# A change to a kernel

A Trainium2 kernel in Tile. Each change is traced through the code before it is run; then its result is given, and at the end why.

## The reference

~~~python
import numpy as np
import jax
import jax.numpy as jnp
def _softmax(x, axis=-1):
    return jax.nn.softmax(x, axis=axis)
def _gelu(x):
    return jax.nn.gelu(x, approximate=True)
def _silu(x):
    return jax.nn.silu(x)
def _sigmoid(x):
    return jax.nn.sigmoid(x)
def _layernorm(x, axis=-1, eps=1e-05):
    m = jnp.mean(x, axis=axis, keepdims=True)
    v = jnp.var(x, axis=axis, keepdims=True)
    return (x - m) / jnp.sqrt(v + eps)
def _scatter_add(tgt, idx, src, axis=0):
    return tgt.at[idx].add(src)
def _segment_sum(src, seg, n):
    return jax.ops.segment_sum(src, seg, n)
kernel_name = 'mk_seq_postln_d1_jaxref_r4_66ff6c'
def setup_inputs(seed: int=0):
    np.random.seed(seed)
    _w = jnp.asarray
    def _L0_attn_setup():
        import jax, jax.numpy as jnp
        import numpy as np
        HID = 512
        H = 16
        QLR = 384
        KVLR = 128
        DN = 128
        DR = 64
        DV = 128
        DQ = DN + DR
        B = 2
        S = 512
        THETA = 10000.0
        EPS = 1e-06
        def rms_norm(x, w, eps=EPS):
            x32 = x.astype(jnp.float32)
            var = jnp.mean(x32 * x32, axis=-1, keepdims=True)
            return (w * (x32 * jax.lax.rsqrt(var + eps))).astype(x.dtype)
        def rotate_half(x):
            x1, x2 = jnp.split(x, 2, axis=-1)
            return jnp.concatenate((-x2, x1), axis=-1)
        def rope_tables(seq_len, dim, base=THETA):
            inv_freq = 1.0 / base ** (jnp.arange(0, dim, 2, dtype=jnp.float32) / dim)
            t = jnp.arange(seq_len, dtype=jnp.float32)
            freqs = jnp.outer(t, inv_freq)
            emb = jnp.concatenate((freqs, freqs), -1)
            return (jnp.cos(emb), jnp.sin(emb))
        key = jax.random.key(seed)
        ks = jax.random.split(key, 8)
        sd = lambda fan_in: 1.0 / np.sqrt(fan_in)
        return {'hidden_states': jax.random.normal(ks[0], (B, S, HID), jnp.float32), 'w_qa': jax.random.normal(ks[1], (QLR, HID), jnp.float32) * sd(HID), 'q_a_ln_w': jnp.ones((QLR,), jnp.float32), 'w_qb': jax.random.normal(ks[2], (H * DQ, QLR), jnp.float32) * sd(QLR), 'w_kva': jax.random.normal(ks[3], (KVLR + DR, HID), jnp.float32) * sd(HID), 'kv_a_ln_w': jnp.ones((KVLR,), jnp.float32), 'w_kvb': jax.random.normal(ks[4], (H * (DN + DV), KVLR), jnp.float32) * sd(KVLR), 'w_o': jax.random.normal(ks[5], (HID, H * DV), jnp.float32) * sd(H * DV)}
    _L0_attn_in = _L0_attn_setup()
    def _L0_ffn_setup():
        import jax, jax.numpy as jnp
        import numpy as np
        key = jax.random.key(seed)
        k1, k2, k3, k4 = jax.random.split(key, 4)
        B, S, D_IN, D_OUT = (4, 1024, 512, 512)
        x = jax.random.normal(k1, (B, S, D_IN), dtype=jnp.float32)
        weight = jax.random.normal(k2, (D_OUT, D_IN), dtype=jnp.float32) * 0.02
        scale_weight = jax.random.uniform(k3, (D_OUT,), dtype=jnp.float32, minval=0.5, maxval=1.5)
        bias = jax.random.normal(k4, (D_OUT,), dtype=jnp.float32) * 0.02
        return {'x': x, 'weight': weight, 'scale_weight': scale_weight, 'bias': bias}
    _L0_ffn_in = _L0_ffn_setup()
    _d = {'L0_attn_hidden_states': _L0_attn_in['hidden_states'], 'L0_attn_w_qa': _L0_attn_in['w_qa'], 'L0_attn_q_a_ln_w': _L0_attn_in['q_a_ln_w'], 'L0_attn_w_qb': _L0_attn_in['w_qb'], 'L0_attn_w_kva': _L0_attn_in['w_kva'], 'L0_attn_kv_a_ln_w': _L0_attn_in['kv_a_ln_w'], 'L0_attn_w_kvb': _L0_attn_in['w_kvb'], 'L0_attn_w_o': _L0_attn_in['w_o'], 'L0_ffn_weight': _L0_ffn_in['weight'], 'L0_ffn_scale_weight': _L0_ffn_in['scale_weight'], 'L0_ffn_bias': _L0_ffn_in['bias']}
    _x0 = _d['L0_attn_hidden_states']
    _d['L0_attn_hidden_states'] = jax.random.normal(jax.random.fold_in(jax.random.key(seed), 1), (1, 2048, 512), dtype=_x0.dtype)
    del _x0
    return _d
def reference(L0_attn_hidden_states, L0_attn_w_qa, L0_attn_q_a_ln_w, L0_attn_w_qb, L0_attn_w_kva, L0_attn_kv_a_ln_w, L0_attn_w_kvb, L0_attn_w_o, L0_ffn_weight, L0_ffn_scale_weight, L0_ffn_bias):
    def _L0_attn_ref(hidden_states, w_qa, q_a_ln_w, w_qb, w_kva, kv_a_ln_w, w_kvb, w_o):
        import jax, jax.numpy as jnp
        import numpy as np
        HID = 512
        H = 16
        QLR = 384
        KVLR = 128
        DN = 128
        DR = 64
        DV = 128
        DQ = DN + DR
        B = 2
        S = 512
        THETA = 10000.0
        EPS = 1e-06
        def rms_norm(x, w, eps=EPS):
            x32 = x.astype(jnp.float32)
            var = jnp.mean(x32 * x32, axis=-1, keepdims=True)
            return (w * (x32 * jax.lax.rsqrt(var + eps))).astype(x.dtype)
        def rotate_half(x):
            x1, x2 = jnp.split(x, 2, axis=-1)
            return jnp.concatenate((-x2, x1), axis=-1)
        def rope_tables(seq_len, dim, base=THETA):
            inv_freq = 1.0 / base ** (jnp.arange(0, dim, 2, dtype=jnp.float32) / dim)
            t = jnp.arange(seq_len, dtype=jnp.float32)
            freqs = jnp.outer(t, inv_freq)
            emb = jnp.concatenate((freqs, freqs), -1)
            return (jnp.cos(emb), jnp.sin(emb))
        b, s, _ = hidden_states.shape
        scale = DQ ** (-0.5)
        cos, sin = rope_tables(s, DR)
        cq = rms_norm(hidden_states @ w_qa.T, q_a_ln_w)
        q = (cq @ w_qb.T).reshape(b, s, H, DQ).transpose(0, 2, 1, 3)
        q_nope, q_pe = (q[..., :DN], q[..., DN:])
        q_pe = q_pe * cos + rotate_half(q_pe) * sin
        ckv = hidden_states @ w_kva.T
        k_pe = ckv[..., KVLR:].reshape(b, s, 1, DR).transpose(0, 2, 1, 3)
        k_pe = k_pe * cos + rotate_half(k_pe) * sin
        ckv_l = rms_norm(ckv[..., :KVLR], kv_a_ln_w)
        kv = (ckv_l @ w_kvb.T).reshape(b, s, H, DN + DV).transpose(0, 2, 1, 3)
        k_nope, v = (kv[..., :DN], kv[..., DN:])
        q_full = jnp.concatenate([q_nope, q_pe], axis=-1)
        k_full = jnp.concatenate([k_nope, jnp.broadcast_to(k_pe, (b, H, s, DR))], axis=-1)
        scores = jnp.einsum('bhqd,bhkd->bhqk', q_full, k_full) * scale
        causal = jnp.triu(jnp.ones((s, s), dtype=bool), k=1)
        scores = jnp.where(causal, -jnp.inf, scores)
        attn = jax.nn.softmax(scores.astype(jnp.float32), axis=-1).astype(q_full.dtype)
        out = jnp.einsum('bhqk,bhkd->bhqd', attn, v)
        out = out.transpose(0, 2, 1, 3).reshape(b, s, H * DV)
        return out @ w_o.T
    def _L0_ffn_ref(x, weight, scale_weight, bias):
        import jax, jax.numpy as jnp
        import numpy as np
        w = weight * scale_weight[:, None]
        out = jnp.einsum('bsi,oi->bso', x, w) + bias
        return out
    x = L0_attn_hidden_states
    x = _layernorm(x + _L0_attn_ref(x, L0_attn_w_qa, L0_attn_q_a_ln_w, L0_attn_w_qb, L0_attn_w_kva, L0_attn_kv_a_ln_w, L0_attn_w_kvb, L0_attn_w_o), axis=-1)
    x = _layernorm(x + _L0_ffn_ref(x, L0_ffn_weight, L0_ffn_scale_weight, L0_ffn_bias), axis=-1)
    return x
_drawn_inputs = setup_inputs
def setup_inputs(seed=0):
    import zlib
    import numpy as np
    out = dict(_drawn_inputs(seed))
    spreads = {'L0_attn_q_a_ln_w': (1.0, 0.6), 'L0_attn_kv_a_ln_w': (1.0, 0.2)}
    factors = {'L0_ffn_bias': 3.389}
    for name, (base, spread) in spreads.items():
        noise = np.random.default_rng([zlib.crc32(name.encode()), seed]).standard_normal(out[name].shape)
        drawn = base * np.exp(spread * noise) if base else spread * noise
        out[name] = jnp.asarray(drawn.astype(out[name].dtype))
    for name, factor in factors.items():
        out[name] = (out[name] * factor).astype(out[name].dtype)
    return out
~~~

## The kernel

This version passes the check below. Parts that the changes do not touch are left out, as marked.

~~~python
import math
from contextlib import ExitStack
import concourse.bass as bass
import concourse.tile as tile
from concourse import mybir
from concourse._compat import with_exitstack
from concourse.masks import make_identity
F16 = mybir.dt.float16
BF16 = mybir.dt.bfloat16
F32 = mybir.dt.float32
F32R = mybir.dt.float32r
AF = mybir.ActivationFunctionType
ALU = mybir.AluOpType
AX = mybir.AxisListType
PSUM = bass.MemoryType.PSUM
DRAM = bass.MemoryType.DRAM
P = 128
S = 2048
HID = 512
H = 16
LT = 3
KT = 4
NB = 4
QB = 512
NPAIR = H // 2
SM_SCALE = 192 ** -0.5
V_UP = 1024.0
# ... lines 28 to 41 left out
def mla_block(ctx: ExitStack, tc: tile.TileContext, a, out):
    nc = tc.nc
    dram = ctx.enter_context(tc.tile_pool(name="dram", bufs=1, space=DRAM))
    const = ctx.enter_context(tc.tile_pool(name="const", bufs=1))
    small = ctx.enter_context(tc.tile_pool(name="small", bufs=6))
    def move(queue, dst, src):
        queue.dma_start(dst.bitcast(F32), src.bitcast(F32))
    def split(ps, h, l, scale=None):
        if scale is None:
            nc.scalar.activation(h, ps, AF.Copy)
            nc.vector.tensor_tensor(l, ps, h.bitcast(F32), ALU.subtract)
        else:
            nc.scalar.activation(h, ps, AF.Copy, scale=scale)
            nc.vector.scalar_tensor_tensor(l, ps, scale, h.bitcast(F32), ALU.mult, ALU.subtract)
    cq_d = [dram.tile([P, 2, LT, QB], F32R, name=f"cq_d{b}") for b in range(NB)]
# ... lines 57 to 63 stand in the diff
    nc.vector.tensor_copy(identb, ident)
    maskb = const.tile([P, P], BF16, name="maskb")
    nc.gpsimd.dma_start(maskb, a["mask"])
    ones = const.tile([P, 1], F32, name="ones")
    nc.vector.memset(ones, 1.0)
    nhalf = const.tile([P, 4], F32, name="nhalf")
    nc.vector.memset(nhalf, -0.5)
    qln = const.tile([P, LT], F32, name="qln")
    nc.scalar.dma_start(qln, a["qln"])
    kvln = const.tile([P, 1], F32, name="kvln")
    nc.scalar.dma_start(kvln, a["kvln"])
# ... lines 75 to 151 stand in the diff
                for x_, w_ in ((xh, wkv[0]), (xh, wkv[1]), (xl, wkv[0])):
                    nc.tensor.matmul(ps[:, :256], x_[:, kt, cols], w_[:, kt, :], start=n == 0, stop=n == 11)
                    n += 1
# ... lines 155 to 185 stand in the diff
                    nc.tensor.matmul(
# ... lines 187 to 224 stand in the diff
                    nc.tensor.matmul(
                        ps, w[:, i, lt, x * P : (x + 1) * P], cq[:, k, lt, :], start=n == 0, stop=n == 8
                    )
                    n += 1
            for k in range(2):
                nc.vector.tensor_tensor(prod[:, k, x, :], ps, cs[:, k ^ x, :], ALU.mult)
            yield
# ... lines 232 to 257 stand in the diff
                    nc.tensor.matmul(
                        ps, w[:, i, lt, j * P : (j + 1) * P], cq[:, k, lt, :], start=n == 0, stop=n == 8
                    )
                    n += 1
            split(ps, qn[:, 0, j, :], qn[:, 1, j, :], kvln)
            if j == 1:
                state["qn", b, p] = qn
            yield
# ... lines 266 to 274 stand in the diff
        pe = state["pe", b, p // 2]
        qh, ql = qn[:, 0, j, qs], qn[:, 1, j, qs]
        qp = pe[:, 2 * (p % 2) + j, qs]
        ops = [(qh, Kn, 0), (qh, Kn, 1), (ql, Kn, 0), (qp, Kp, 0), (qp, Kp, 1)]
        n = 0
        for lhs, K, i in ops:
            nc.tensor.matmul(ps[:, :w], lhs, K[:, i, c0 : c0 + w], start=n == 0, stop=n == 4)
# ... lines 282 to 288 stand in the diff
        nt = len(cks)
# ... lines 290 to 296 stand in the diff
                score(ps[:, ci, :], c0, w, b, p, j, qt, d if 0 <= d < w else None)
            v = ps[:, : len(ck), :w]
            nc.vector.tensor_reduce(neg[:, ti : ti + 1], v, axis=AX.XY, op=ALU.max, negate=True)
            tiles.append((v, ck[0][0], len(ck), w))
        bias = small.tile([P, 1], F32, tag="bias", name="bias")
        if nt == 1:
            nc.vector.tensor_scalar(bias, neg[:, 0:1], r, None, ALU.mult)
        else:
            nc.vector.tensor_scalar(bias, neg[:, 0:1], neg[:, 1:2], r, ALU.min, ALU.mult)
        pr = pool.tile([P, nk], F32, tag="pr", name=f"pr{b}_{p}_{qt}_{j}")
        sums = small.tile([P, 2], F32, tag="sums", name="sums")
        for ti, (v, c0, n, w) in enumerate(tiles):
            nc.scalar.activation(
                pr[:, c0 : c0 + n * w].rearrange("p (a c) -> p a c", a=n),
# ... lines 311 to 313 left out
                scale=r,
                accum_out=sums[:, ti : ti + 1],
            )
        inv = small.tile([P, 1], F32, tag="inv", name="inv")
        if nt == 1:
            nc.vector.tensor_scalar(inv, sums[:, 0:1], 1.0 / P_UP, None, ALU.mult)
# ... lines 320 to 337 stand in the diff
        nc.vector.tensor_reduce(neg, ps[:, :, :nk], axis=AX.X, op=ALU.max, negate=True)
        bias = small.tile([P, 2], F32, tag="bias", name="bias")
        nc.vector.tensor_scalar(bias, neg, r, None, ALU.mult)
        pr = pool.tile([P, 2, nk], F32, tag="pr", name=f"pr{b}_{p}_{qt}")
        sums = small.tile([P, 2], F32, tag="sums", name="sums")
        for j in range(2):
            nc.scalar.activation(
                pr[:, j, :], ps[:, j, :nk], AF.Exp, bias=bias[:, j : j + 1], scale=r, accum_out=sums[:, j : j + 1]
            )
# ... lines 347 to 352 stand in the diff
            nc.scalar.activation(hl[:, j, 0, :], pr[:, j, :], AF.Copy, scale=iv)
            nc.vector.scalar_tensor_tensor(hl[:, j, 1, :], pr[:, j, :], iv, hl[:, j, 0, :], ALU.mult, ALU.subtract)
        nc.sync.dma_start_transpose(
# ... lines 356 to 376 stand in the diff
            try:
                next(fillers[0])
                n -= 1
            except StopIteration:
                fillers.pop(0)
# ... lines 382 to 462 stand in the diff
    def layer_norm(dst, src):
        st = small.tile([P, 6], F32, tag="bn", name="bn")
        nc.vector.bn_stats(st, src)
        mv = small.tile([P, 2], F32, tag="mv", name="mv")
        nc.vector.bn_aggr(mv, st)
# ... lines 468 to 521 stand in the diff
    wqa = np.asarray(i["L0_attn_w_qa"])
    wqb = np.asarray(i["L0_attn_w_qb"]).reshape(H, 192, LT * P)
    wkva = np.asarray(i["L0_attn_w_kva"])
    wkvb = np.asarray(i["L0_attn_w_kvb"]).reshape(H, 256, P)
    wo = np.asarray(i["L0_attn_w_o"])
    d = {}
    d["x"] = x.reshape(S // P, P, HID)
    d["xT"] = x.T.reshape(KT, P, 2 * NB, 256).transpose(2, 1, 0, 3)
    pe = wkva[P:]
    w = np.concatenate([wkva[:P], pe, pe[32:], pe[:32]], 0)
    d["wkv"] = w.T.reshape(KT, P, 256).transpose(1, 0, 2)
# ... lines 533 to 536 left out
    wpe = wqb[:, P:].reshape(4, 4, 2, 32, LT, P)
# ... lines 538 to 549 left out
    csq = np.stack([np.tile(cos.T, (4, 1)), np.tile(sin.T, (4, 1))], 1)
    d["csq"] = csq.reshape(P, 2, NB, QB).transpose(2, 0, 1, 3)
    csk = np.stack([np.concatenate([cos, cos], 1), np.concatenate([-sin, sin], 1)], 1)
    d["csk"] = csk.reshape(2 * NB, 2, P, 2, 64).transpose(0, 2, 1, 3, 4)
    d["mask"] = np.triu(np.full((P, P), NEG, f32), 1)
    return {k: np.ascontiguousarray(v) for k, v in d.items()}
def kernel(**inputs):
    import concourse.bacc as bacc
    from concourse.bass_utils import run_bass_kernel_spmd
    arrays = _layout(inputs)
    nc = bacc.Bacc("TRN2", target_bir_lowering=False, num_devices=1)
    args = {
        k: nc.dram_tensor(f"in_{k}_dram", v.shape, mybir.dt.from_np(v.dtype), kind="ExternalInput").ap()
# ... lines 563 to 569 stand in the diff
~~~

## The check

Each version is built for the chip and then run in the instruction-level simulator with its race detector on. The run must end, and the outputs must be finite and agree with the reference within bounds. A version can fail by a data race, a semaphore race, a deadlock, NaN or inf, wrong values, a read of memory that it has not written, or a refusal by the build. The simulator fills memory that was never written with NaN and refuses most reads of bytes that still belong to an earlier tile. Tile gives a tile its slot at its first write; tiles of one tag take their slots in the order in which the code first writes them, while other ready work may be reordered; a deadlock over slots is found when the kernel is built.

## Change 1, to the kernel above

~~~diff
--- before.py
+++ after.py
@@ -57,7 +57,8 @@
     wq_d = [dram.tile([P, 2, LT, 512], F32R, name=f"wq_d{g}") for g in range(4)]
     wpe_d = [dram.tile([P, 2, LT, 256], F32R, name=f"wpe_d{g}") for g in range(4)]
     wvo_d = [dram.tile([P, 2, 2, HID], F32R, name=f"wvo_d{p}") for p in range(NPAIR)]
-    ot_d = [dram.tile([P, H, P], F32, name=f"ot_d{t}") for t in range(S // P)]
+    pe_d = [dram.tile([2, 2, P, QB], F32R, name=f"pe_d{g}") for g in range(2)]
+    ot_d = [[dram.tile([P, 4, 256], F32, name=f"ot_d{b}_{p}") for p in range(NPAIR)] for b in range(NB)]
     ident = const.tile([P, P], F32, name="ident")
     make_identity(nc, ident)
     identb = const.tile([P, P], BF16, name="identb")
@@ -75,77 +76,90 @@
     kvln_o = const.tile([P, 1], F32, name="kvln_o")
     nc.vector.tensor_scalar_mul(kvln_o, kvln, 1.0 / (V_UP * P_UP))
     rq = const.tile([P, S // P], F32, name="rq")
-    ctx_b = ctx.enter_context(ExitStack())
-    kv = ctx_b.enter_context(tc.tile_pool(name="kv", bufs=1))
+    ctx_kv = ctx.enter_context(ExitStack())
+    kv = ctx_kv.enter_context(tc.tile_pool(name="kv", bufs=1))
     Kn = kv.tile([P, 2, S], F32R, name="Kn")
     Kp = kv.tile([P, 2, S], F32R, name="Kp")
     V = [kv.tile([P, 2, 4, P], F16, name=f"V{b}") for b in range(NB)]
-    blk = ctx_b.enter_context(tc.tile_pool(name="blk", bufs=1))
-    ps_s = ctx_b.enter_context(tc.tile_pool(name="ps_s", bufs=3, space=PSUM))
-    ps_m = ctx_b.enter_context(tc.tile_pool(name="ps_m", bufs=2, space=PSUM))
-    ctx_a = ExitStack()
+    blk = ctx.enter_context(tc.tile_pool(name="blk", bufs=2, side="right"))
+    ctx_p = ctx.enter_context(ExitStack())
+    prj = ctx_p.enter_context(tc.tile_pool(name="prj", bufs=1, side="right"))
+    psum = {}
+    ctx_a = ctx.enter_context(ExitStack())
+    psum["m"] = ctx_a.enter_context(tc.tile_pool(name="ps_m0", bufs=4, space=PSUM, side="right"))
+    psum["s"] = ctx_a.enter_context(tc.tile_pool(name="ps_s0", bufs=2, space=PSUM))
     blk0 = ctx_a.enter_context(tc.tile_pool(name="blk0", bufs=2))
     pa = ctx_a.enter_context(tc.tile_pool(name="pa", bufs=1))
     pa2 = ctx_a.enter_context(tc.tile_pool(name="pa2", bufs=2))
-    def load_split(src, shape, name, queue, pieces):
-        h = pa.tile(shape, F32R, name=f"{name}_h")
-        l = pa.tile(shape, F32R, name=f"{name}_l")
-        for i in range(pieces):
-            raw = pa2.tile([P] + list(shape[2:]), F32, tag="wraw", name=f"{name}_raw{i}")
-            queue.dma_start(raw, src[:, i])
-            split(raw, h[:, i], l[:, i])
+    def load_split(src, n, name, queue, step):
+        h = pa.tile([P, KT, n], F32R, name=f"{name}_h")
+        l = pa.tile([P, KT, n], F32R, name=f"{name}_l")
+        for i in range(0, KT, step):
+            raw = pa2.tile([P, step, n], F32, tag="wraw", name=f"{name}_raw{i}", bufs=3)
+            queue.dma_start(raw, src[:, i : i + step])
+            split(raw, h[:, i : i + step], l[:, i : i + step])
         return h, l
-    def weights_q(g):
+    def weights_q(g, direct=None):
         wk = pa.tile([P, 4, P], F32, tag="wk", name=f"wk{g}")
         nc.sync.dma_start(wk, a["wk"][:, 4 * g : 4 * g + 4])
         for lt in range(LT):
             sc = qln[:, lt : lt + 1]
-            raw = pa2.tile([P, 4, P], F32, tag="wraw", name=f"wqb{g}_{lt}")
+            raw = pa2.tile([P, 4, P], F32, tag="wraw", name=f"wqb{g}_{lt}", bufs=3)
             nc.sync.dma_start(raw, a["wqb"][g, :, lt])
-            ps = ps_m.tile([P, 512], F32, tag="m", name=f"ps_wq{g}_{lt}")
+            ps = psum["m"].tile([P, 512], F32, tag="m", name=f"ps_wq{g}_{lt}")
             for j in range(4):
                 nc.tensor.matmul(ps[:, j * P : (j + 1) * P], raw[:, j, :], wk[:, j, :], start=True, stop=True)
             st = pa2.tile([P, 2, 512], F32R, tag="st", name=f"wst{g}_{lt}")
-            split(ps, st[:, 0], st[:, 1], sc)
-            move(nc.gpsimd, wq_d[g][:, :, lt], st)
+            if direct is None:
+                split(ps, st[:, 0], st[:, 1], sc)
+                move(nc.sync, wq_d[g][:, :, lt], st)
+            else:
+                to = direct[0][:, :, lt]
+                split(ps[:, :256], to[:, 0], to[:, 1], sc)
+                split(ps[:, 256:], st[:, 0, 256:], st[:, 1, 256:], sc)
+                move(nc.sync, wq_d[g][:, :, lt, :256], to)
+                move(nc.sync, wq_d[g][:, :, lt, 256:], st[:, :, 256:])
             yield
         for lt in range(LT):
             sc = qln[:, lt : lt + 1]
-            raw = pa2.tile([P, 256], F32, tag="wraw", name=f"rpe{g}_{lt}")
+            raw = pa2.tile([P, 256], F32, tag="wraw", name=f"rpe{g}_{lt}", bufs=3)
             nc.sync.dma_start(raw, a["wpe"][:, lt, g])
-            st = pa2.tile([P, 2, 256], F32R, tag="st", name=f"wpst{g}_{lt}")
-            split(raw, st[:, 0], st[:, 1], sc)
-            move(nc.gpsimd, wpe_d[g][:, :, lt], st)
+            if direct is None:
+                to = pa2.tile([P, 2, 256], F32R, tag="st", name=f"wpst{g}_{lt}")
+            else:
+                to = direct[1][:, :, lt]
+            split(raw, to[:, 0], to[:, 1], sc)
+            move(nc.sync, wpe_d[g][:, :, lt], to)
     def weights_o(h):
         wv = pa.tile([P, P], F32, tag="wv", name=f"wv{h}")
         nc.sync.dma_start(wv, a["wv"][:, h])
-        wo = pa2.tile([P, HID], F32, tag="wraw", name=f"wo{h}")
+        wo = pa2.tile([P, HID], F32, tag="wraw", name=f"wo{h}", bufs=3)
         nc.sync.dma_start(wo, a["wo"][:, h])
-        ps = ps_m.tile([P, 512], F32, tag="m", name=f"ps_wo{h}")
+        ps = psum["m"].tile([P, 512], F32, tag="m", name=f"ps_wo{h}")
         nc.tensor.matmul(ps, wv, wo, start=True, stop=True)
         st = pa2.tile([P, 2, HID], F32R, tag="st", name=f"wost{h}")
         split(ps, st[:, 0], st[:, 1], kvln_o)
-        move(nc.gpsimd, wvo_d[h // 2][:, :, h % 2], st)
+        move(nc.sync, wvo_d[h // 2][:, :, h % 2], st)
         yield
     def rsqrt(dst, ms, n, eps):
         t = small.tile([P, 4], F32, tag="rs", name="rs_t")
         nc.gpsimd.tensor_scalar_add(t[:, :n], ms, eps)
         nc.gpsimd.tensor_tensor(dst, t[:, :n], nhalf[:, :n], ALU.pow)
-    def project_x(hb, wkv, wqa):
+    def project_x(hb, wkv, wqa, direct=None):
         b, o = hb // 2, (hb % 2) * 256
         half = slice(o, o + 256)
-        xh = pa.tile([P, KT, 256], F32R, tag="xh", name=f"xh{hb}")
-        xl = pa.tile([P, KT, 256], F32R, tag="xl", name=f"xl{hb}")
-        for kt in range(KT):
-            xr = pa2.tile([P, 256], F32, tag="xr", name=f"xr{hb}_{kt}")
-            nc.sync.dma_start(xr, a["xT"][hb, :, kt])
-            split(xr, xh[:, kt, :], xl[:, kt, :])
+        xh = pa2.tile([P, KT, 256], F32R, tag="xh", name=f"xh{hb}")
+        xl = pa2.tile([P, KT, 256], F32R, tag="xl", name=f"xl{hb}")
+        for kt in range(0, KT, 2):
+            xr = pa2.tile([P, 2, 256], F32, tag="wraw", name=f"xr{hb}_{kt}", bufs=3)
+            nc.sync.dma_start(xr, a["xT"][hb, :, kt : kt + 2])
+            split(xr, xh[:, kt : kt + 2], xl[:, kt : kt + 2])
         csk = pa.tile([P, 2, 2, 64], F32, tag="csk", name=f"csk{hb}")
         nc.sync.dma_start(csk, a["csk"][hb])
         yield
-        pt = ps_m.tile([P, 2, 2, P], F32, tag="m", name=f"ps_kt{hb}")
+        flip = []
         for i in range(2):
-            ps = ps_m.tile([P, 512], F32, tag="m", name=f"ps_kv{hb}_{i}")
+            ps = psum["m"].tile([P, 512], F32, tag="m", name=f"ps_kv{hb}_{i}")
             cols = slice(i * P, (i + 1) * P)
             n = 0
             for kt in range(KT):
@@ -155,31 +169,27 @@
             junk = pa2.tile([P, P], F32, tag="junk", name="junk")
             ms = small.tile([P, 1], F32, tag="ms", name="ms")
             nc.scalar.activation(junk, ps[:, :P], AF.Square, scale=P ** -0.5, accum_out=ms)
-            rk = small.tile([P, 2], F32, tag="rk", name="rk")
-            rsqrt(rk[:, 0:1], ms, 1, 1e-6)
-            nc.gpsimd.tensor_scalar_mul(rk[:, 1:2], rk[:, 0:1], V_UP)
-            t = 2 * (hb % 2) + i
-            vh, vl = V[b][:, 0, t, :], V[b][:, 1, t, :]
-            nc.scalar.activation(vh, ps[:, :P], AF.Copy, scale=rk[:, 1:2])
-            nc.vector.scalar_tensor_tensor(vl, ps[:, :P], rk[:, 1:2], vh, ALU.mult, ALU.subtract)
-            nk = pa2.tile([P, P], F32, tag="nk", name="nk")
-            nc.vector.tensor_scalar(nk, ps[:, :P], rk[:, 0:1], None, ALU.mult)
             rot = pa2.tile([P, 2, 64], F32, tag="rot", name="rot")
             nc.vector.tensor_tensor(
                 rot, ps[:, P:256].rearrange("p (a d) -> p a d", a=2), csk[:, i], ALU.mult
             )
+            rk = small.tile([P, 2], F32, tag="rk", name="rk")
+            rsqrt(rk[:, 0:1], ms, 1, 1e-6)
+            nk = pa2.tile([P, P], F32, tag="nk", name="nk")
+            nc.vector.tensor_scalar(nk, ps[:, :P], rk[:, 0:1], None, ALU.mult)
             kp = pa2.tile([P, 2, 64], F32, tag="kp", name="kp")
             for d in range(2):
                 nc.gpsimd.tensor_tensor(kp[:, d, :], rot[:, 0, :], rot[:, 1, :], ALU.add)
-            nc.tensor.transpose(pt[:, 0, i, :], nk, ident)
-            nc.tensor.transpose(pt[:, 1, i, :], kp.rearrange("p a d -> p (a d)"), ident)
+            t = 2 * (hb % 2) + i
+            vh, vl = V[b][:, 0, t, :], V[b][:, 1, t, :]
+            nc.scalar.activation(vh, nk, AF.Copy, scale=V_UP)
+            nc.vector.scalar_tensor_tensor(vl, nk, V_UP, vh, ALU.mult, ALU.subtract)
+            flip.append((nk, kp))
+            query_norms()
             yield
-        cols = slice(hb * 256, (hb + 1) * 256)
-        for k_, K in ((0, Kn), (1, Kp)):
-            split(pt[:, k_].rearrange("p a c -> p (a c)"), K[:, 0, cols], K[:, 1, cols])
-        acc = pa.tile([P, 256], F32, tag="acc", name=f"acc{hb}")
+        acc = pa2.tile([P, 256], F32, tag="acc", name=f"acc{hb}")
         for lt in range(LT):
-            ps = ps_m.tile([P, 512], F32, tag="m", name=f"ps_cq{hb}_{lt}")
+            ps = psum["m"].tile([P, 512], F32, tag="m", name=f"ps_cq{hb}_{lt}")
             n = 0
             for kt in range(KT):
                 for w_, x_ in ((wqa[0], xh), (wqa[0], xl), (wqa[1], xh)):
@@ -187,38 +197,54 @@
                         ps[:, :256], w_[:, kt, lt * P : (lt + 1) * P], x_[:, kt, :], start=n == 0, stop=n == 11
                     )
                     n += 1
-            st = pa2.tile([P, 2, 256], F32R, tag="st", name=f"cqst{hb}_{lt}")
-            split(ps[:, :256], st[:, 0], st[:, 1])
-            move(nc.gpsimd, cq_d[b][:, :, lt, half], st)
-            sq = pa2.tile([P, 256], F32, tag="sq", name=f"sq{hb}_{lt}")
-            sq = acc if lt == 0 else sq
+            if direct is None:
+                st = pa2.tile([P, 2, 256], F32R, tag="st", name=f"cqst{hb}_{lt}")
+                split(ps[:, :256], st[:, 0], st[:, 1])
+                move(nc.sync, cq_d[b][:, :, lt, half], st)
+            else:
+                split(ps[:, :256], direct[:, 0, lt, half], direct[:, 1, lt, half])
+            sq = pa2.tile([P, 256], F32, tag="sq", name=f"sq{hb}_{lt}") if lt else acc
             nc.scalar.activation(sq, ps[:, :256], AF.Square, scale=(LT * P) ** -0.5)
             if lt:
                 nc.gpsimd.tensor_tensor(acc, acc, sq, ALU.add)
+            if lt == 1:
+                pt = psum["m"].tile([P, 2, 2, P], F32, tag="m", name=f"ps_kt{hb}")
+                for i, (nk, kp) in enumerate(flip):
+                    nc.tensor.transpose(pt[:, 0, i, :], nk, ident)
+                    nc.tensor.transpose(pt[:, 1, i, :], kp.rearrange("p a d -> p (a d)"), ident)
+                cols = slice(hb * 256, (hb + 1) * 256)
+                for k_, K in ((0, Kn), (1, Kp)):
+                    split(pt[:, k_].rearrange("p a c -> p (a c)"), K[:, 0, cols], K[:, 1, cols])
             yield
-        ps = ps_m.tile([P, 512], F32, tag="m", name=f"ps_rq{hb}")
-        for t in range(2):
-            nc.tensor.matmul(ps[:, t : t + 1], acc[:, t * P : (t + 1) * P], ones, start=True, stop=True)
-        msq = small.tile([P, 2], F32, tag="msq", name="msq")
-        nc.vector.tensor_copy(msq, ps[:, :2])
-        rc = rq[:, 2 * hb : 2 * hb + 2]
-        rsqrt(rc, msq, 2, 1e-6)
-        nc.gpsimd.tensor_scalar_mul(rc, rc, SM_SCALE)
-        yield
+        norms.append((hb, acc))
+    norms = []
+    def query_norms():
+        while norms:
+            hb, acc = norms.pop()
+            ps = psum["m"].tile([P, 512], F32, tag="m", name=f"ps_rq{hb}")
+            for t in range(2):
+                nc.tensor.matmul(ps[:, t : t + 1], acc[:, t * P : (t + 1) * P], ones, start=True, stop=True)
+            msq = small.tile([P, 2], F32, tag="msq", name="msq")
+            nc.vector.tensor_copy(msq, ps[:, :2])
+            rc = rq[:, 2 * hb : 2 * hb + 2]
+            rsqrt(rc, msq, 2, 1e-6)
+            nc.gpsimd.tensor_scalar_mul(rc, rc, SM_SCALE)
     state = {}
     def load_block(b):
-        cq = blk.tile([P, 2, LT, QB], F32R, tag="cq", name=f"cq{b}")
-        move(nc.scalar, cq, cq_d[b])
-        cs = blk.tile([P, 2, QB], F32, tag="cs", name=f"cs{b}")
-        nc.scalar.dma_start(cs, a["csq"][b])
+        cq = prj.tile([P, 2, LT, QB], F32R, tag="cq", name=f"cq{b}")
+        if b:
+            move(nc.gpsimd, cq, cq_d[b])
+        cs = prj.tile([P, 2, QB], F32, tag="cs", name=f"cs{b}")
+        nc.gpsimd.dma_start(cs, a["csq"][b])
         state["cq"], state["cs"] = cq, cs
-    def project_pe(b, g):
-        w = blk.tile([P, 2, LT, 256], F32R, tag="wpe", name=f"wpe{b}_{g}")
-        move(nc.gpsimd, w, wpe_d[g])
+    def project_pe(b, g, direct=None):
+        w = prj.tile([P, 2, LT, 256], F32R, tag="wpe", name=f"wpe{b}_{g}") if direct is None else direct
+        if direct is None:
+            move(nc.gpsimd, w, wpe_d[g])
         cq, cs = state["cq"], state["cs"]
-        prod = blk.tile([P, 2, 2, QB], F32, tag="prod", name=f"prod{b}_{g}")
+        prod = prj.tile([P, 2, 2, QB], F32, tag="prod", name=f"prod{b}_{g}")
         for x in range(2):
-            ps = ps_m.tile([P, QB], F32, tag="m", name=f"ps_pe{b}_{g}_{x}")
+            ps = psum["m"].tile([P, QB], F32, tag="m", name=f"ps_pe{b}_{g}_{x}")
             n = 0
             for lt in range(LT):
                 for i, k in ((0, 0), (0, 1), (1, 0)):
@@ -232,26 +258,38 @@
         rp, tp = prod[:, 0], prod[:, 1]
         nc.gpsimd.tensor_tensor(rp[:, 0, :], rp[:, 0, :], rp[:, 1, :], ALU.subtract)
         nc.gpsimd.tensor_tensor(rp[:, 1, :], tp[:, 0, :], tp[:, 1, :], ALU.add)
-        ph = blk.tile([P, 2, QB], F32R, tag="ph", name=f"ph{b}_{g}")
+        ph = prj.tile([P, 2, QB], F32R, tag="ph", name=f"ph{b}_{g}")
         pl = tp.bitcast(F32R)
         nc.scalar.activation(ph, rp, AF.Copy)
         nc.vector.tensor_tensor(pl, rp, ph.bitcast(F32), ALU.subtract)
-        pe = blk.tile([P, 4, QB], F32R, tag="pe", name=f"pe{b}_{g}", bufs=2)
-        for j in range(4):
+        pe = blk.tile([P, 4, QB], F32R, tag="pe", name=f"pe{b}_{g}")
+        if direct is not None:
+            for j in range(4):
+                for i in range(2):
+                    for x in range(2):
+                        r0 = 64 * i + 32 * x
+                        move((nc.scalar, nc.sync)[x], pe[r0 : r0 + 32, j, :], (ph, pl)[i][32 * j : 32 * j + 32, x, :])
+        else:
+            for i, src in enumerate((ph, pl)):
+                move(nc.gpsimd, pe_d[g % 2][i].rearrange("x p n -> p x n"), src)
             for i in range(2):
                 for x in range(2):
                     r0 = 64 * i + 32 * x
-                    move(nc.scalar, pe[r0 : r0 + 32, j, :], (ph, pl)[i][32 * j : 32 * j + 32, x, :])
+                    move(
+                        nc.gpsimd,
+                        pe[r0 : r0 + 32],
+                        pe_d[g % 2][i, x].rearrange("(j r) n -> r j n", j=4),
+                    )
         state["pe", b, g] = pe
-        yield
-    def project_nope(b, p):
-        w = blk.tile([P, 2, LT, 256], F32R, tag="wq", name=f"wq{b}_{p}")
+    def project_nope(b, p, direct=None):
+        w = prj.tile([P, 2, LT, 256], F32R, tag="wq", name=f"wq{b}_{p}") if direct is None else direct
         c0 = (p % 2) * 256
-        move(nc.gpsimd, w, wq_d[p // 2][:, :, :, c0 : c0 + 256])
+        if direct is None:
+            move(nc.gpsimd, w, wq_d[p // 2][:, :, :, c0 : c0 + 256])
         cq = state["cq"]
-        qn = blk.tile([P, 2, 2, QB], F32R, tag="qn", name=f"qn{b}_{p}", bufs=2)
+        qn = blk.tile([P, 2, 2, QB], F32R, tag="qn", name=f"qn{b}_{p}")
         for j in range(2):
-            ps = ps_m.tile([P, QB], F32, tag="m", name=f"ps_qn{b}_{p}_{j}")
+            ps = psum["m"].tile([P, QB], F32, tag="m", name=f"ps_qn{b}_{p}_{j}")
             n = 0
             for lt in range(LT):
                 for i, k in ((0, 0), (0, 1), (1, 0)):
@@ -266,9 +304,9 @@
     def project(b, p):
         if p == 0:
             load_block(b)
-        yield from project_nope(b, p)
         if p % 2 == 0:
             yield from project_pe(b, p // 2)
+        yield from project_nope(b, p)
     def score(ps, c0, w, b, p, j, qt, masked):
         qs = slice(qt * P, (qt + 1) * P)
         qn = state["qn", b, p]
@@ -282,7 +320,7 @@
             if n == 1 and masked is not None:
                 nc.tensor.matmul(ps[:, masked : masked + P], identb, maskb, start=False, stop=False)
             n += 1
-    def softmax_head(pool, b, p, j, qt, nk, PT):
+    def head_scores(pool, b, p, j, qt, nk):
         t = 4 * b + qt
         r = rq[:, t : t + 1]
         cks = chunks(nk)
@@ -290,7 +328,7 @@
         neg = small.tile([P, 2], F32, tag="neg", name="neg")
         tiles = []
         for ti, ck in enumerate(cks):
-            ps = ps_s.tile([P, 2, 512], F32, tag="s", name=f"s{b}_{p}_{qt}_{j}_{ti}")
+            ps = psum["s"].tile([P, 2, 512], F32, tag="s", name=f"s{b}_{p}_{qt}_{j}_{ti}")
             w = ck[0][1]
             for ci, (c0, w) in enumerate(ck):
                 d = nk - P - c0
@@ -320,18 +358,23 @@
         else:
             nc.vector.tensor_scalar(inv, sums[:, 0:1], sums[:, 1:2], 1.0 / P_UP, ALU.add, ALU.mult)
         nc.vector.reciprocal(inv, inv)
+        return pr, inv
+    def head_probs(pool, b, p, j, qt, nk, PT, pr, inv):
         hl = pool.tile([P, 2, nk], F16, tag="hl", name=f"hl{b}_{p}_{qt}_{j}")
-        nc.scalar.activation(hl[:, 0, :], pr, AF.Copy, scale=inv)
-        nc.vector.scalar_tensor_tensor(hl[:, 1, :], pr, inv, hl[:, 0, :], ALU.mult, ALU.subtract)
+        step = nk if nk <= 1024 else nk // 2
+        for c in range(0, nk, step):
+            s = slice(c, c + step)
+            nc.scalar.activation(hl[:, 0, s], pr[:, s], AF.Copy, scale=inv)
+            nc.vector.scalar_tensor_tensor(hl[:, 1, s], pr[:, s], inv, hl[:, 0, s], ALU.mult, ALU.subtract)
         n2 = 2 * nk
         nc.sync.dma_start_transpose(
             PT[:, j * n2 : (j + 1) * n2].rearrange("p (k q) -> p k q", q=P), hl.rearrange("p a c -> p (a c)")
         )
-    def softmax_pair(pool, b, p, qt, nk, PT):
+    def pair_scores(pool, b, p, qt, nk):
         t = 4 * b + qt
         r = rq[:, t : t + 1]
         w = max(nk, 256)
-        ps = ps_s.tile([P, 2, 512], F32, tag="s", name=f"s{b}_{p}_{qt}")
+        ps = psum["s"].tile([P, 2, 512], F32, tag="s", name=f"s{b}_{p}_{qt}")
         for j in range(2):
             score(ps[:, j, :], 0, w, b, p, j, qt, nk - P)
         neg = small.tile([P, 2], F32, tag="neg", name="neg")
@@ -347,6 +390,8 @@
         inv = small.tile([P, 2], F32, tag="inv", name="inv")
         nc.vector.tensor_scalar(inv, sums, 1.0 / P_UP, None, ALU.mult)
         nc.vector.reciprocal(inv, inv)
+        return pr, inv
+    def pair_probs(pool, b, p, qt, nk, PT, pr, inv):
         hl = pool.tile([P, 2, 2, nk], F16, tag="hl", name=f"hl{b}_{p}_{qt}")
         for j in range(2):
             iv = inv[:, j : j + 1]
@@ -356,21 +401,23 @@
             PT[:, : 4 * nk].rearrange("p (k q) -> p k q", q=P), hl.rearrange("p j a c -> p (j a c)")
         )
     def values(b, p, qt, nk, PT):
-        t = 4 * b + qt
         kts = nk // P
         v = PT[:, : 4 * nk].rearrange("p (j a k q) -> p j a k q", j=2, a=2, k=kts)
-        ps = ps_m.tile([P, 512], F32, tag="m", name=f"o{b}_{p}_{qt}")
+        ps = psum["m"].tile([P, 512], F32, tag="m", name=f"o{b}_{p}_{qt}")
         n = 0
         for k in range(kts):
+            if k == kts // 2:
+                yield
             vt = V[k // 4]
             for i, l in ((0, 0), (0, 1), (1, 0)):
                 nc.tensor.matmul(
                     ps[:, :256], vt[:, i, k % 4, :], v[:, :, l, k, :], start=n == 0, stop=n == 3 * kts - 1
                 )
                 n += 1
-        ot = blk.tile([P, 256], F32, tag="ot", name=f"ot{b}_{p}_{qt}", bufs=2)
+        ot = blk.tile([P, 256], F32, tag="ot", name=f"ot{b}_{p}_{qt}")
         nc.scalar.activation(ot, ps[:, :256], AF.Copy)
-        nc.gpsimd.dma_start(ot_d[t][:, 2 * p : 2 * p + 2, :].rearrange("p h q -> p (h q)"), ot)
+        nc.gpsimd.dma_start(ot_d[b][p][:, qt, :], ot)
+        yield
     fillers = []
     def fill(n=1):
         while n > 0 and fillers:
@@ -382,81 +429,123 @@
     def drain():
         while fillers:
             fill()
-    for _ in weights_q(0):
+    load_block(0)
+    wpe0 = prj.tile([P, 2, LT, 256], F32R, tag="wpe", name="wpe0_0")
+    wq0 = prj.tile([P, 2, LT, 256], F32R, tag="wq", name="wq0_0")
+    wkv = load_split(a["wkv"], 256, "wkv", nc.sync, 2)
+    wqa = load_split(a["wqa"], LT * P, "wqa", nc.sync, 1)
+    for hb in range(2):
+        for _ in project_x(hb, wkv, wqa, state["cq"]):
+            pass
+    for _ in weights_q(0, (wq0, wpe0)):
         pass
-    wkv = load_split(a["wkv"], [P, KT, 256], "wkv", nc.sync, KT)
-    wqa = load_split(a["wqa"], [P, KT, LT * P], "wqa", nc.sync, KT)
-    for hb in range(2):
-        for _ in project_x(hb, wkv, wqa):
-            pass
-    for _ in project(0, 0):
+    query_norms()
+    for _ in project_nope(0, 0, wq0):
         pass
-    extra = [weights_q(1)]
-    for i in range(6):
-        extra.append(project_x(i + 2, wkv, wqa))
-        if i in (1, 3):
-            extra.append(weights_q(2 + i // 2))
-    extra += [weights_o(h) for h in range(H)]
-    def extra_gen():
-        for e in extra:
-            yield from e
-    eg = extra_gen()
-    pending = []
-    def units(pool, b):
+    for _ in project_pe(0, 0, wpe0):
+        pass
+    def rest_of_x():
+        for i in range(2, 8):
+            yield from project_x(i, wkv, wqa)
+        query_norms()
+    def rest_of_w():
+        for g in range(1, 4):
+            yield from weights_q(g)
+        for h in range(H):
+            yield from weights_o(h)
+    side = [rest_of_x(), rest_of_w()]
+    probs, vals = [], []
+    def flush(q, n):
+        while len(q) > n:
+            q.pop(0)()
+    def units(pool, ring, b):
+        slots = ring.shape[1] // (2048 * (b + 1))
+        lag = min(slots - 1, 3)
+        def later(f, *args):
+            return lambda: f(*args)
         for p in range(NPAIR):
             if p + 1 < NPAIR:
-                nxt = project(b, p + 1)
+                fillers.append(project(b, p + 1))
             elif b + 1 < NB:
-                nxt = project(b + 1, 0)
-            else:
-                nxt = iter(())
-            fillers.append(nxt)
+                fillers.append(project(b + 1, 0))
+            if b == NB - 1 and p == NPAIR - 1:
+                ctx_p.close()
+                state["pcr"] = ctx.enter_context(tc.tile_pool(name="pcr", bufs=2, side="right", reuse_waits="tile"))
             for qt in range(4):
                 nk = (4 * b + qt + 1) * P
-                PT = pool.tile([P, 4 * nk], F16, tag="PT", name=f"PT{b}_{p}_{qt}", bufs=3)
+                s0 = (4 * p + qt) % slots * 2048 * (b + 1)
+                PT = ring[:, s0 : s0 + 4 * nk]
+                vg = values(b, p, qt, nk, PT)
                 if nk <= 512:
-                    softmax_pair(pool, b, p, qt, nk, PT)
+                    pi = pair_scores(pool, b, p, qt, nk)
+                    flush(probs, 0)
+                    probs.append(later(pair_probs, pool, b, p, qt, nk, PT, *pi))
+                    fill()
+                    if b == 0:
+                        next(side[0], None)
+                        next(side[1], None)
+                        if qt % 2:
+                            next(side[0], None)
+                    run_values(lag)
+                    run_values(lag)
                 else:
                     for j in range(2):
-                        softmax_head(pool, b, p, j, qt, nk, PT)
-                fill()
-                if b == 0:
-                    for _ in range(2):
-                        next(eg, None)
-                if len(pending) >= 1:
-                    values(*pending.pop(0))
-                pending.append((b, p, qt, nk, PT))
+                        pi = head_scores(pool, b, p, j, qt, nk)
+                        flush(probs, 0)
+                        probs.append(later(head_probs, pool, b, p, j, qt, nk, PT, *pi))
+                        if j:
+                            fill()
+                        run_values(lag)
+                vals.append([vg, 0])
             drain()
-    units(blk0, 0)
-    for _ in eg:
-        pass
-    while pending:
-        values(*pending.pop(0))
+    def run_values(depth):
+        for _ in range(1 + max(0, len(vals) - depth)):
+            if len(vals) >= depth:
+                next(vals[0][0])
+                vals[0][1] += 1
+                if vals[0][1] == 2:
+                    vals.pop(0)
+    def finish():
+        flush(probs, 0)
+        while vals:
+            run_values(1)
+    ring0 = pa.tile([P, 3 * 2048], F16, name="ring0")
+    units(blk0, ring0, 0)
+    for g in side:
+        for _ in g:
+            pass
+    finish()
     ctx_a.close()
-    ctx_m = ExitStack()
-    blk13 = ctx_m.enter_context(tc.tile_pool(name="blk13", bufs=2))
-    for b in range(1, NB):
-        units(blk13, b)
-    while pending:
-        values(*pending.pop(0))
+    ctx_m = ctx.enter_context(ExitStack())
+    psum["m"] = ctx_m.enter_context(tc.tile_pool(name="ps_m", bufs=2, space=PSUM, side="right", reuse_waits="tile"))
+    ctx_s = ctx.enter_context(ExitStack())
+    psum["s"] = ctx_s.enter_context(tc.tile_pool(name="ps_s", bufs=3, space=PSUM, reuse_waits="tile"))
+    blk13 = ctx_m.enter_context(tc.tile_pool(name="blk13", bufs=2, reuse_waits="tile"))
+    ring = blk13.tile([P, 12 * 2048], F16, name="ring", bufs=1)
+    with tc.manual_schedule(engines={mybir.EngineType.PE}):
+        for b in range(1, NB):
+            units(blk13, ring, b)
+    pcr = state["pcr"]
+    wvo = [pcr.tile([P, 2, 2, HID], F32R, name=f"wvo{p}", bufs=1) for p in range(2)]
+    for p in range(2):
+        move(nc.gpsimd, wvo[p], wvo_d[p])
+    ctx_s.close()
+    ps_a = ctx.enter_context(tc.tile_pool(name="ps_a", bufs=4, space=PSUM, reuse_waits="tile"))
+    finish()
     ctx_m.close()
-    ctx_b.close()
-    pc = ctx.enter_context(tc.tile_pool(name="pc", bufs=1))
-    pc2 = ctx.enter_context(tc.tile_pool(name="pc2", bufs=2))
-    ps_a = ctx.enter_context(tc.tile_pool(name="ps_a", bufs=4, space=PSUM))
-    ps_f = ctx.enter_context(tc.tile_pool(name="ps_f", bufs=2, space=PSUM))
-    wvo = []
-    for p in range(NPAIR):
-        w = pc.tile([P, 2, 2, HID], F32R, name=f"wvo{p}")
-        move(nc.scalar if p % 2 else nc.gpsimd, w, wvo_d[p])
-        wvo.append(w)
+    ctx_kv.close()
+    ps_f = ctx.enter_context(tc.tile_pool(name="ps_f", bufs=2, space=PSUM, reuse_waits="tile"))
+    pc = ctx.enter_context(tc.tile_pool(name="pc", bufs=1, reuse_waits="tile"))
+    for p in range(2, NPAIR):
+        wvo.append(pc.tile([P, 2, 2, HID], F32R, name=f"wvo{p}"))
+        move((nc.gpsimd, nc.scalar)[p % 2], wvo[p], wvo_d[p])
     fsc = pc.tile([P, HID], F32, name="fsc")
-    nc.scalar.dma_start(fsc, a["fsc"].partition_broadcast(P))
+    nc.gpsimd.dma_start(fsc, a["fsc"].partition_broadcast(P))
     fb = pc.tile([P, HID], F32, name="fb")
-    nc.scalar.dma_start(fb, a["fb"].partition_broadcast(P))
+    nc.gpsimd.dma_start(fb, a["fb"].partition_broadcast(P))
     fw = pc.tile([P, 2, KT, HID], F32R, name="fw")
-    for kt in range(KT):
-        raw = pc2.tile([P, HID], F32, tag="fraw", name=f"fraw{kt}")
+    def load_fw(kt):
+        raw = pc.tile([P, HID], F32, tag="xb", name=f"fraw{kt}", bufs=2)
         nc.scalar.dma_start(raw, a["fw"][:, kt])
         nc.vector.tensor_tensor(raw, raw, fsc, ALU.mult)
         split(raw, fw[:, 0, kt, :], fw[:, 1, kt, :])
@@ -468,54 +557,80 @@
         r = small.tile([P, 1], F32, tag="lnr", name="lnr")
         rsqrt(r, mv[:, 1:2], 1, 1e-5)
         nc.vector.tensor_scalar(dst, src, mv[:, 0:1], r, ALU.subtract, ALU.mult)
-    def out_proj(t):
-        o = pc2.tile([P, H, P], F32, tag="o", name=f"o{t}")
-        nc.sync.dma_start(o, ot_d[t])
-        x = pc2.tile([P, HID], F32, tag="x", name=f"x{t}")
-        nc.sync.dma_start(x, a["x"][t])
-        o_h = pc2.tile([P, H, P], F32R, tag="oh", name=f"oh{t}")
-        o_l = pc2.tile([P, H, P], F32R, tag="ol", name=f"ol{t}")
-        for q in range(2):
-            s = slice(8 * q, 8 * q + 8)
-            split(o[:, s], o_h[:, s], o_l[:, s])
-        ps = ps_a.tile([P, HID], F32, tag="acc", name=f"acc{t}")
-        n = 0
-        for h in range(H):
-            w = wvo[h // 2]
-            for l, i in ((o_h, 0), (o_h, 1), (o_l, 0)):
-                nc.tensor.matmul(ps, l[:, h, :], w[:, i, h % 2, :], start=n == 0, stop=n == 3 * H - 1)
-                n += 1
-        y = pc2.tile([P, HID], F32, tag="y", name=f"y{t}")
-        nc.vector.tensor_tensor(y, ps, x, ALU.add)
-        x1 = pc2.tile([P, HID], F32, tag="x1", name=f"x1_{t}", bufs=3)
-        layer_norm(x1, y)
+    def latent(b, p, last):
+        o = pcr.tile([P, 4, 256], F32, tag="o", name=f"o{b}_{p}")
+        nc.sync.dma_start(o, ot_d[b][p])
+        if last and p >= 4:
+            oh = pc.tile([P, 4, 256], F32R, name=f"oh{b}_{p}")
+            ol = pc.tile([P, 4, 256], F32R, name=f"ol{b}_{p}")
+        else:
+            oh = pcr.tile([P, 4, 256], F32R, tag="oh", name=f"oh{b}_{p}")
+            ol = pcr.tile([P, 4, 256], F32R, tag="ol", name=f"ol{b}_{p}")
+        split(o, oh, ol)
+        return oh, ol
+    def accumulate(acc, p, t, oh, ol):
+        for j in range(2):
+            c = slice(j * P, (j + 1) * P)
+            for n, (l, i) in enumerate(((oh, 0), (oh, 1), (ol, 0))):
+                nc.tensor.matmul(
+                    acc,
+                    l[:, t, c],
+                    wvo[p][:, i, j, :],
+                    start=p == 0 and j == 0 and n == 0,
+                    stop=p == NPAIR - 1 and j == 1 and n == 2,
+                )
+    def first_norm(b, t, acc):
+        x = pc.tile([P, HID], F32, tag="x", name=f"x{b}_{t}", bufs=3)
+        nc.sync.dma_start(x, a["x"][4 * b + t])
+        x1 = pc.tile([P, HID], F32, tag="x1", name=f"x1_{b}_{t}", bufs=5)
+        nc.vector.tensor_tensor(x, acc, x, ALU.add)
+        layer_norm(x1, x)
         return x1
     def ffn(t, x1):
         pt = ps_f.tile([P, KT, P], F32, tag="tp", name=f"tp{t}")
         for kt in range(KT):
             nc.tensor.transpose(pt[:, kt, :], x1[:, kt * P : (kt + 1) * P], ident)
-        xt = pc2.tile([P, 2, KT, P], F32R, tag="xt", name=f"xt{t}")
+        xt = pc.tile([P, 2, KT, P], F32R, tag="xt", name=f"xt{t}", bufs=2)
         split(pt, xt[:, 0], xt[:, 1])
+        xb = pc.tile([P, HID], F32, tag="xb", name=f"xb{t}", bufs=2)
+        nc.gpsimd.tensor_tensor(xb, x1, fb, ALU.add)
+        yield 1
         ps = ps_f.tile([P, HID], F32, tag="ff", name=f"ff{t}")
         n = 0
         for kt in range(KT):
             for l, i in ((0, 0), (0, 1), (1, 0)):
                 nc.tensor.matmul(ps, xt[:, l, kt, :], fw[:, i, kt, :], start=n == 0, stop=n == 11)
                 n += 1
-        xb = pc2.tile([P, HID], F32, tag="xb", name=f"xb{t}")
-        nc.gpsimd.tensor_tensor(xb, x1, fb, ALU.add)
-        y = pc2.tile([P, HID], F32, tag="y2", name=f"y2_{t}")
-        nc.vector.tensor_tensor(y, ps, xb, ALU.add)
-        z = pc2.tile([P, HID], F32, tag="z", name=f"z{t}")
-        layer_norm(z, y)
-        nc.scalar.dma_start(out[0, t * P : (t + 1) * P, :], z)
-    prev = None
-    for t in range(S // P):
-        x1 = out_proj(t)
-        if prev is not None:
-            ffn(*prev)
-        prev = (t, x1)
-    ffn(*prev)
+        nc.vector.tensor_tensor(xb, ps, xb, ALU.add)
+        layer_norm(xb, xb)
+        nc.scalar.dma_start(out[0, t * P : (t + 1) * P, :], xb)
+    def advance():
+        with tc.high_priority(offset=400):
+            if late and next(late[0], None) is None:
+                late.pop(0)
+    CUT = 2
+    late = []
+    for b in range(NB):
+        last = b == NB - 1
+        accs = [ps_a.tile([P, HID], F32, tag="acc", name=f"acc{b}_{t}") for t in range(4)]
+        for p in range(CUT if last else NPAIR):
+            oh, ol = latent(b, p, last)
+            for t in range(4):
+                accumulate(accs[t], p, t, oh, ol)
+            if b == 0 and p >= 4:
+                load_fw(p - 4)
+            advance()
+        if last:
+            rest = [latent(b, p, True) for p in range(CUT, NPAIR)]
+        for t in range(4):
+            if last:
+                for p in range(CUT, NPAIR):
+                    accumulate(accs[t], p, t, *rest[p - CUT])
+                    if t == 0 or p in (5, 7):
+                        advance()
+            late.append(ffn(4 * b + t, first_norm(b, t, accs[t])))
+    while late:
+        advance()
 def _layout(i):
     import numpy as np
     x = np.asarray(i["L0_attn_hidden_states"])[0]
@@ -563,7 +678,7 @@
         for k, v in arrays.items()
     }
     out = nc.dram_tensor("out_0_dram", (1, S, HID), F32, kind="ExternalOutput").ap()
-    with tile.TileContext(nc) as tc:
+    with tile.TileContext(nc, schedule_with_timeline_sim=True) as tc:
         mla_block(tc, args, out)
     r = run_bass_kernel_spmd(nc, [{f"in_{k}_dram": v for k, v in arrays.items()}], core_ids=[0])
     return r.results[0]["out_0_dram"]
~~~

### Trace

**Step 1. Hunks in order.**
- DRAM: `ot_d[t]` becomes `ot_d[b][p]`, [P,4,256]; `pe_d` is new.
- Pools: `blk` moves to the right side, and the new `prj` is there too. `psum["m"]` has 4 bufs and `psum["s"]` has 2 two-bank tiles, later 2 and 3.
- `load_split`, `weights_q`, `weights_o`: three-slot `wraw`, and `direct` destinations.
- `project_x`: V comes from `nk`, transposes are deferred to lt == 1, and norms go through `query_norms`.
- `project_pe`: a bounce through `pe_d`. `project_nope` runs after it.
- `softmax_*` is split into scores and probs. `values` becomes a generator.
- Driver: `ring0`, `ring`, `lag`, `run_values`, `finish`, manual PE order.
- Tail: `pcr`, `pc`, `latent`, `accumulate`, `advance`.

**Step 2. Direct weights and cq.** `load_block(0)` only allocates `cq` and loads `cs`. The two `project_x` calls write `direct[:, 0/1, lt, half]` for both halves before `project_nope(0, 0, wq0)`. `wq0` and `wpe0` get lt 0..2 in `weights_q(0, ...)`. Columns 256.. of `wq_d[0]` come from `st` and columns :256 from `to`, so the later read of p = 1 finds written bytes.

**Step 3. Norms and K.** Could `rq` be read before it is written? `query_norms()` runs after `weights_q(0)`, covering hb 1; hb 0 is popped inside hb 1. For block 1, `side` is exhausted, ending in `query_norms()`. `pt` is one bank with four start=True transposes on disjoint columns and nothing accumulates there, so clearing the bits harms nothing. K for block 0 is complete before its first score.

**Step 4. PE bounce.** The write `pe_d[g % 2][i].rearrange("x p n -> p x n")` stores source partition 32j+r. The read `"(j r) n -> r j n"` gives row r, head j. The destination is 32 partitions from `r0`, the same map as the direct form. Both go through Tile-tracked DRAM tiles, whose generated semaphores order them.

**Step 5. PSUM.** Block 0: 4 + 2·2 = 8 banks. Main: 2 + 3·2 = 8. Tail: `ps_a` 4 beside `ps_m` 2 gives 6, then 4 + `ps_f` 2 tags·2 gives 8. It fits.

**Step 6. SBUF in bytes, block 0.** kv 40960, blk 34816, prj 40960 and blk0 16384. pa: 8192+12288+2048+512+1024+12288 = 36352. pa2: 6144+8192+16384+4·1024+2048+2048 = 38912. Sum 208384. Constants are 1248 and eleven `small` tags are 11·6·32 = 2112. Total 211744 against about 212,800, so it fits by about 1,100 bytes. Main: 3360+40960+34816+40960+(49152+16384+16384) = 202016. Tail: pc 131072, pcr 40960, blk 34816 and 3360 make 210208, which fits.

**Step 7. Ring, block 0.** Does a deferred `values` read its slot before the overwrite is issued? slots = 6144//2048 = 3, lag = 2. Unit 1 flushes probs(0). Unit 2 flushes probs(1), then two `run_values(2)` calls finish v0. Unit 4 flushes probs(3) into slot 0, after v0. The last units are emptied by `finish()`. Each generator has exactly two yields, at `k == kts // 2` (k = 0 for kts = 1) and at the end. The order is sound here.

**Step 8. Ring, inside block 1.** slots = 24576//4096 = 6, lag = min(5,3) = 3. Units 0..2 only append. Unit 3 enters with three entries; j = 0 advances v0 by half and j = 1 ends it, then v3 is appended. Unit u therefore runs v(u−3), and slot (u−3)%6 is next written for unit u+3. Inside the block this holds. The last unit, 31, leaves `vals` = [29, 30, 31].

**Step 9. Block 1 to block 2.** `for b in range(1, NB): units(blk13, ring, b)` has no `finish()` between blocks, and the slot size changes from 4096 to 6144. Pending regions in elements:
- v29: 29%6 = 5, start 20480.
- v30: 30%6 = 0, start 0, nk = 896, so 0..3584.
- v31: 31%6 = 1, start 4096, nk = 1024, so 4096..8192.

Block 2 unit 0 has s0 = 0 and nk = 1152. Head 0 goes to 0..2304 and head 1 to 2304..4608; slots = 4, lag = 3.

Trace of unit 0:
- j = 0: scores, flush of block 1's last head, `run_values(3)` with len 3, one iteration, first half of v29.
- j = 1: scores, then `flush(probs, 0)` issues head 0's `dma_start_transpose` into 0..2304. Only then does `run_values(3)` finish v29.

Unit 1, j = 0 flushes head 1 into 2304..4608, and only after that does `next(vals[0][0])` issue v30's first matmuls. v30 reads 0..3584, which block 2's probabilities now fill. v31 is issued in unit 2. By then 4096..4608 and, from unit 1 (s0 = 6144, nk = 1280, head 0 to 6144..8704), 6144..8192 have been replaced.

**Step 10. Can anything put v30 before that transpose?** Tile derives its dependencies from the traced order. The traced order is write, then read, on one tile `ring`, so v30 is made to wait for the new data. Manual PE order does not change this. It is no race, no unwritten memory and no cycle: the bytes are finite fp16 of the same tile.

**Step 11. Effect.** v30 views its region as blocks of seven. For j = 0, a = 1 it takes blocks 7..13, of which 7 and 8 are high parts of the new head 0 and the rest low parts. For j = 1, a = 0 it takes blocks 14..20, mixing low parts of head 0 with high parts of head 1. Heads 14 and 15 for query tiles 6 and 7, 256 rows, get attention of other queries over misplaced keys. With rough unit-scale inputs this moves those rows by a few hundredths before the layer norm, far above the hi/lo split arithmetic. The bounds themselves are not printed.

**Step 12. Block 2 to block 3.** Pending v29..v31 sit at 6144, 12288 and 18432. Block 3 has slots 3 and lag 2. Unit 0 j = 0 runs two iterations and ends v29, and writes begin at 0..3328. v30 ends in unit 1 j = 0, before unit 1's head 0 goes to 8192... v31 ends in unit 1 j = 1, before unit 2 writes 16384... This transition closes.

**Step 13. Tail.** `ot_d[b][p][:, qt, :]` is written for all qt before `latent`, the last ones in `finish()`. `accumulate` starts each bank once, at p = 0, j = 0, n = 0, and stops at p = 7. Four accumulators use four separate banks. At p = 7 of block 3 `fillers` gets nothing, so `ctx_p.close()` leaves no later user of `prj`.

**Step 14. Weighing.** The block 1 to block 2 ring overlap follows from program order and occurs on every schedule. Build space is tight but sums below the limit, and no slot cycle was found. The forecast is finite but wrong values in rows 768..1023; the remaining doubt is how loose the bounds are.

Verdict before the run: it gives wrong values (chance of passing: 14 in 100).

### Result

The version gave wrong values.

~~~text
output 0 (1, 2048, 512): relative error 2.094e-02 (under 2e-2 is asked for); farthest at (0, 770, 184): 0.28931379318237305 for 0.6483908891677856
~~~

## Trying a fix

Step 9 found it: row 770 in the message lies in rows 768..1023, whose deferred values read `ring` after block 2 refilled it; 2.094e-02 exceeds 2e-2. The `s0` line must place block 2's first units off the pending regions, keeping the carry-over that `finish()` would end.

~~~diff
--- before.py
+++ after.py
@@ -474,5 +474,5 @@
             for qt in range(4):
                 nk = (4 * b + qt + 1) * P
-                s0 = (4 * p + qt) % slots * 2048 * (b + 1)
+                s0 = (4 * p + qt + (2 if b > 1 else 0)) % slots * 2048 * (b + 1)
                 PT = ring[:, s0 : s0 + 4 * nk]
                 vg = values(b, p, qt, nk, PT)
~~~

Block 2 now starts at 12288, then 18432 after v29 ends, then 0 after v30. At 0, head 0 stops at 2816, below v31's 4096; head 1 follows v31. Block 3 starts at 16384 after v29, then writes 0..3584 while v31 holds 6144..12288, and head 1 follows v31. Space and matmul order stay as they were. The new risk is a miscounted overlap or a smaller wrong value that the first one hid; both look unlikely. Chance of passing: 94 in 100.

The patched version passed the check.

The pass bears out the move of block 2's first units, though the patched version was not run on a chip. The patch cures the fault: pending values are read before their elements are refilled, and the carry-over between blocks stays, with no `finish()` added. The block 3 shift was not tested alone. The constant 2 holds for these slot sizes and lags; no other place shows the slip.

## Why change 1 failed

The deciding rule comes from the code. `ring` is one tile sliced by hand, and Tile's dependencies follow the order in which the code is traced, so a deferred read gets whatever was traced into its slice before it. Before the change each unit had its own `PT` tile, allocated with `bufs=3`; a slot passed on only after the last use of its tile, whatever the block.

A chip would be harmed too, because the wrong order is in the program itself.

The trace in hindsight. The forecast was right, and steps 9 and 10 decided it. Step 11's "a few hundredths before the layer norm" was a guess. The farthest element is off by about 0.359 after the last layer norm, while the relative error only just exceeds the bound, which settles the doubt about how loose the bounds are. The build accepted the memory layout, as steps 5 and 6 expected, though no message prints its totals. The closing of the block 2 to block 3 change in step 12 recounts correctly for the failing version; the patched version places both blocks elsewhere. The trace named no second fault, and the pass of the patched version showed none.

To carry over. When a change carves slots by hand out of one tile and the slot size varies between phases, list the reads still pending at each phase change with their element ranges, and check that each is issued before a new write into its range.
